# A change to a kernel

A Trainium2 kernel in raw Bass. Each change is traced through the code before it is run; then its result is given, and at the end why.

## The inputs

From the reference program:

~~~python
kernel_name = 'mk_xattn_ffn_d1_seqx_r4_185b08'
~~~

The reference program's inputs, by name, type and shape:

~~~text
x: float32 [8, 512, 256]
ctx_1024: float32 [8, 512, 256]
fside_1xSxS2_0: float32 [1, 512, 512]
mask_BxS2_bk0: bool [8, 512]
L0_xattn_in_proj_w: float32 [768, 256]
L0_xattn_in_proj_b: float32 [768]
L0_xattn_out_proj_w: float32 [256, 256]
L0_xattn_out_proj_b: float32 [256]
L0_ffn_w_gate: float32 [704, 256]
L0_ffn_w_up: float32 [704, 256]
L0_ffn_w_down: float32 [256, 704]
~~~

## The kernel

This version passes the check below. Parts that the changes do not touch are left out, as marked.

~~~python
from contextlib import ExitStack
import concourse.bass as bass
from concourse import mybir
P = 128
F32 = mybir.dt.float32
F32R = mybir.dt.float32r
U32 = mybir.dt.uint32
U8 = mybir.dt.uint8
ALU = mybir.AluOpType
ACT = mybir.ActivationFunctionType
AX = mybir.AxisListType
H, D = 16, 16
BLOCK = 16
MASKED = -(2.0 ** 100)
BIG = 3.0e38
LN_EPS = 1e-5
MIN_SCALE = 1e-12
MAGIC = 1.5 * 2.0 ** 22
TIE_DOWN = 1.0 + 2.0 ** -22
def xattn_ffn(nc, x, ctx, bias, mask, w_in, b_in, w_out, b_out, w_gate, w_up, w_down, out):
    B, S, E = x.shape
    I = w_gate.shape[0]
    NT = S // P
    EC = E // P
    SC = S // P
    TILES = 32
    UNIT = 8
    ROWS = B * NT
    IC = -(-I // P)
    ILAST = I - (IC - 1) * P
    NXB, NHB = E // BLOCK, I // BLOCK
    SCALE = float(D) ** -0.5
    assert (S, E, EC, NT) == (512, 256, 2, 4) and 2 * I <= 3 * 512
    x_v = x.rearrange("b (t p) e -> p (b t) e", p=P)
    out_v = out.rearrange("b (t p) e -> p (b t) e", p=P)
# ... lines 36 to 38 left out
    with cx:
        def sb(name, shape, dt=F32):
            return cx.enter_context(nc.sbuf_tensor(name, shape, dt))
        def sem(name):
            return cx.enter_context(nc.semaphore(name))
# ... lines 44 to 51 left out
        def cut(*shape):
            n = 1
            for s in shape:
                n *= s
            a = att[:, used[0]:used[0] + n]
            used[0] += n
            assert used[0] <= att.shape[1], used[0]
            names = "abcd"[:len(shape)]
            if len(shape) == 1:
                return a
            return a.rearrange(f"p ({' '.join(names)}) -> p {' '.join(names)}",
                               **{k: s for k, s in zip(names[1:], shape[1:])})
        RING = 8
# ... lines 65 to 76 left out
        row_sum = cut(EC, NT * 8)
        inv_sum = cut(NT * 8)
        inv_exp = cut(NT, 8, D)
        inv_T = cut(S)
        w_inT = cut(EC, 3 * E)
# ... lines 82 to 105 left out
        GU = 2 * I
        w_guT = cut(EC, GU)
        w_dnT = cut(IC, E)
        QW = 2 * IC * E + 2 * I
# ... lines 110 to 134 left out
        psum = cx.enter_context(nc.psum_tensor("psum", [P, 8, 512], F32))
        ps_score, ps_T, ps_O, ps_misc = psum[:, 0:3, :], psum[:, 3:6, :], psum[:, 6, :], psum[:, 7, :]
        PV_AT = (0, 2, 4, 5)
        T_LAG = 5
        TAKE_LAG = 5
# ... lines 140 to 158 left out
        v_ready, v_taken = sem("v_ready"), sem("v_taken")
        r_ready, r_taken = sem("r_ready"), sem("r_taken")
        o_ready, o_taken = sem("o_ready"), sem("o_taken")
        q_high, q_low = sem("q_high"), sem("q_low")
# ... lines 163 to 169 left out
        xbo_ready = sem("xbo_ready")
        inv_step, inv_ready = sem("inv_step"), sem("inv_ready")
        oT_ready = sem("oT_ready")
        stats2_step, meanvar2_ready = sem("stats2_step"), sem("meanvar2_ready")
# ... lines 174 to 188 left out
        def wait(eng, s, value):
            if isinstance(value, int) and value <= 0:
                return
            eng.wait_ge(s, value)
        def batches(eng, body):
            body(0)
            with eng.Fori(1, B - 1) as b:
                body(b)
            body(B - 1)
        def plain(eng):
            eng.sem_inc(waited, 1)
        def is_first(b):
            return isinstance(b, int) and b == 0
        def is_last(b):
            return isinstance(b, int) and b == B - 1
        def tile_of(j):
            u, jj = j // UNIT, j % UNIT
            return u, u // 2, u % 2, (u // 2) * 2 + jj // 4, jj % 4
        def bank_of(j):
            j = j % TILES
            return (j % 3 if j < 30 else j - 30), {0: 2, 1: 2, 2: 5}.get(j, 3)
        def row_tiles(n):
            return range(-2, 6), (6, ROWS - 2), range(ROWS - 2, ROWS + 4)
        def ffn_loop(eng, step):
            first, (lo, hi), last = row_tiles(0)
            for n in first:
                step(n, n % 2)
            with eng.Fori(lo // 2, hi // 2) as pair:
                step(pair * 2, 0)
                step(pair * 2 + 1, 1)
            for n in last:
                step(n, n % 2)
        def live(m):
            return not isinstance(m, int) or 0 <= m < ROWS
        def one(m):
            return bass.ds(m, 1)
        @block.sync
        def _(sp):
# ... lines 227 to 230 left out
            with nc.allow_non_contiguous_dma(reason="biases, 4 bytes a row"):
                sp.dma_start(b_qk[:, :], b_in[0:2 * E].rearrange("(c p) -> p c", p=P)).then_inc(small_in, 16)
            sp.dma_start(bv_bc, b_in[2 * E:3 * E].rearrange("(o e) -> o e", o=1).to_broadcast([P, E])).then_inc(small_in, 16)
            sp.dma_start(bo_bc, b_out.rearrange("(o e) -> o e", o=1).to_broadcast([P, E])).then_inc(small_in, 16)
            sp.dma_start(mask_u8[:, :], mask[0:1, :].to_broadcast([P, S])).then_inc(mask_in, 16)
            for h in range(2):
                sp.dma_start(bias_m[:, 2 * h:2 * h + 2, :], bias_v[:, 2 * h:2 * h + 2, :]).then_inc(bias_in[h], 16)
            sp.dma_start(x1[:, NT:ROWS, :], x_v[:, NT:ROWS, :]).then_inc(xrest_in, 16)
            def stack(n_oct, o, n_tiles_free):
                wait(sp, q_low, n_oct)
                plain(sp)
                wait(sp, score_ready, n_tiles_free)
                plain(sp)
                for j in range(4):
                    rows = slice(32 * j, 32 * j + 32)
# ... lines 246 to 248 left out
                wait(sp, k_low, n_oct)
                plain(sp)
                for j in range(4):
                    rows = slice(32 * j, 32 * j + 32)
# ... lines 253 to 255 left out
            stack(1, 0, 0)
            def body(b):
                if not is_last(b):
                    nb = b + 1
                    wait(sp, tp_ready, 4 * b + 4)
                    plain(sp)
                    sp.dma_start(ctx_n[:, :, :], ctx_v[:, one(nb)].rearrange("p o t e -> p (o t) e")).then_inc(ctx_in, 16)
                    wait(sp, maskneg_ready, b + 1)
                    plain(sp)
                    sp.dma_start(mask_u8[:, :], mask[one(nb), :].to_broadcast([P, S])).then_inc(mask_in, 16)
                stack(2 * b + 2, 1, b * 2 * TILES)
                if not is_last(b):
                    stack(2 * b + 3, 0, b * 2 * TILES + TILES)
                    for h in range(2):
                        sp.wait_ge(biased, b * 2 * TILES + TILES + (2 * h + 2) * UNIT)
                        plain(sp)
                        sp.dma_start(bias_m[:, 2 * h:2 * h + 2, :], bias_v[:, 2 * h:2 * h + 2, :]).then_inc(bias_in[h], 16)
            batches(sp, body)
            sp.wait_ge(oT_ready, 2 * B)
            sp.wait_ge(o_ready, 2 * B)
            for g, w in enumerate((w_gate, w_up)):
                if g == 0:
                    sp.wait_ge(g_pad, 1)
                sp.dma_start(w_gu_nat[:, g, 0:IC - 1, :], w[0:(IC - 1) * P, :].rearrange("(c p) e -> p c e", p=P)).then_inc(g_in, 16)
                sp.dma_start(w_gu_nat[0:ILAST, g, IC - 1, :], w[(IC - 1) * P:I, :]).then_inc(g_in, 16)
            sp.dma_start(w_dn_nat[:, :, :], w_down.rearrange("(c p) n -> p c n", p=P)).then_inc(g_in, 16)
            def step(n, par):
                m = n - 4
                if live(m):
                    wait(sp, fout_ready, m + 1)
                    plain(sp)
                    sp.dma_start(out_v[:, one(m), :].rearrange("p o e -> p (o e)"), f_out[:, par, :]).then_inc(stored[par], 16)
            ffn_loop(sp, step)
            for par in range(2):
                sp.wait_ge(stored[par], 16 * (ROWS // 2))
        @block.gpsimd
        def _(pool):
            pool.memset(ident[:, :], 0.0).then_inc(const_step, 1)
            pool.memset(eps_t[:, :], LN_EPS).then_inc(const_step, 1)
            pool.memset(neg_half[:, :], -0.5).then_inc(const_step, 1)
            pool.wait_ge(const_step, 3)
            pool.affine_select(out=ident[:, :], in_=ident[:, :], compare_op=ALU.not_equal, fill=1.0,
                               base=0, pattern=[[-1, P]], channel_multiplier=1).then_inc(ident_ready, 1)
            pool.memset(vpad, 0.0).then_inc(vpad_zero, 1)
            def rstd_of(n_batch):
                pool.wait_ge(meanvar_ready, 4 * n_batch)
                pool.tensor_tensor(var_eps[:, :], mean_var[:, :, 1], eps_t[:, :], ALU.add).then_inc(vareps_step, 1)
                pool.wait_ge(vareps_step, n_batch)
                pool.tensor_tensor(rstd[:, :], var_eps[:, :], neg_half[:, :], ALU.pow).then_inc(rstd_ready, 1)
            def rstd2_of(b):
                pool.wait_ge(meanvar2_ready, 4 * (b + 1))
                pool.tensor_tensor(var_eps2[:, :], mean_var_b[:, :, 1], eps_t[:, :], ALU.add).then_inc(vareps2_step, 1)
                pool.wait_ge(vareps2_step, b + 1)
                pool.tensor_tensor(rstd2[:, bass.ds(b * NT, NT)], var_eps2[:, :], neg_half[:, :], ALU.pow).then_inc(rstd2_ready, 1)
                pool.wait_ge(rstd2_ready, b + 1)
            def add_bo(b):
                pool.wait_ge(xn_ready, 4 * (b + 1))
                rows = x1[:, bass.ds(b * NT, NT), :]
                pool.tensor_tensor(rows, rows, bo_bc.unsqueeze(1).to_broadcast([P, NT, E]), ALU.add).then_inc(xbo_ready, 1)
            def lows(n_oct):
                pool.wait_ge(q_high, n_oct)
                pool.tensor_tensor(ql[:, :, :], q32, qh[:, :, :].bitcast(F32), ALU.subtract).then_inc(q_low, 1)
                pool.wait_ge(k_high, n_oct)
                pool.tensor_tensor(kl[:, :], k32, kh[:, :].bitcast(F32), ALU.subtract).then_inc(k_low, 1)
            def bias_of(b):
                pool.wait_ge(maskneg_ready, b + 1)
                for tt in range(NT):
                    pool.wait_ge(bias_in[tt // 2], 16 * (b + 1))
                    pool.tensor_tensor(bias_m[:, tt, :], bias_m[:, tt, :], mask_neg, ALU.add).then_inc(bias_ready, 1)
            rstd_of(1)
            bias_of(0)
            lows(1)
            pool.wait_ge(small_in, 48)
            add_bo(0)
            def body(b):
                lows(2 * b + 2)
                if not is_last(b):
                    rstd_of(b + 2)
                    add_bo(b + 1)
                if not is_first(b):
                    rstd2_of(b - 1)
                if not is_last(b):
                    lows(2 * b + 3)
                    bias_of(b + 1)
            batches(pool, body)
            pool.wait_ge(oT_ready, 2 * B)
            pool.wait_ge(o_ready, 2 * B)
            for g in range(2):
                last = pool.memset(w_gu_nat[:, g, IC - 1, :], 0.0)
            last.then_inc(g_pad, 1)
            rstd2_of(B - 1)
            def fp4_round(y, t, ready, n_ready, done, n_step):
                pool.wait_ge(ready, n_ready)
                plain(pool)
                pool.tensor_scalar(t, t, 1.0, MAGIC, ALU.max, ALU.mult).then_inc(p_step, 1)
                pool.wait_ge(p_step, n_step + 1)
                pool.tensor_tensor(y, y, t, ALU.add).then_inc(p_step, 1)
                pool.wait_ge(p_step, n_step + 2)
                return pool.tensor_tensor(y, y, t, ALU.subtract).then_inc(done, 1)
            fp4_round(wq, wt, gw_y, 1, gw_q, 0)
            pool.wait_ge(gw_q, 1)
            pool.tensor_tensor(wq.rearrange("p (n k) -> p n k", k=BLOCK), wq.rearrange("p (n k) -> p n k", k=BLOCK),
                               w_s.unsqueeze(2).to_broadcast([P, QW // BLOCK, BLOCK]), ALU.mult).then_inc(gw_q, 1)
            base = 2
            def step(n, par):
                def steps(m_x, m_h):
                    mx = min(max(m_x, 0), ROWS) if isinstance(m_x, int) else m_x
                    mh = min(max(m_h, 0), ROWS) if isinstance(m_h, int) else m_h
                    return mx * 3 + mh * 2 + base
                m = n - 1
                if live(m):
                    fp4_round(f_hy[:, 1 - par, :], f_ht[:, 1 - par, :], fhy_ready, m + 1, fhr_ready, steps(n + 2, n - 1))
                m = n + 2
                if live(m):
                    y, t = f_xy[:, par, :], f_xt[:, par, :]
                    fp4_round(y, t, fy_ready, m + 1, p_step, steps(n + 2, n))
                    pool.wait_ge(p_step, steps(n + 2, n) + 3)
                    wait(pool, fxT_ready, m - 1)
                    pool.tensor_tensor(f_xq[:, par, :].rearrange("p (n k) -> p n k", k=BLOCK), y.rearrange("p (n k) -> p n k", k=BLOCK),
                                       f_xs[:, par, :].unsqueeze(2).to_broadcast([P, NXB, BLOCK]), ALU.mult).then_inc(fxq_ready, 1)
            ffn_loop(pool, step)
        @block.scalar
        def _(act):
            def maskneg(b):
                act.wait_ge(mask_in, 16 * (b + 1))
                wait(act, bias_ready, 4 * b)
                act.activation(mask_neg, mask_u8[:, :], ACT.Copy, scale=MASKED).then_inc(maskneg_ready, 1)
            def take_T(bp, i):
                act.wait_ge(tp_ready, 4 * bp + i + 1)
                dst = (xnT, ctxT)[i // 2][:, i % 2, :]
                act.activation(dst, psum[:, 4 + i, :] if is_first(bp) else ps_misc, ACT.Copy).then_inc(tp_taken, 1)
            def take_q(n, o, parities=(0, 1)):
                act.wait_ge(q_ready, n + 1)
                wait(act, q_low, n)
                for r in parities:
                    last = act.activation(q32[:, r, :], ps_misc, ACT.Identity, bias=b_q4[:, o, r:r + 1],
                                          scale=parity4[:, r:r + 1])
                if 1 in parities:
                    last.then_inc(q_taken, 1)
            def take_k(n, o):
                act.wait_ge(k_ready, n + 1)
                wait(act, k_low, n)
                act.activation(k32, ps_misc, ACT.Identity, bias=b_qk[:, EC + o:EC + o + 1]).then_inc(k_taken, 1)
# ... lines 399 to 406 left out
            def period(b, o):
                first, last = is_first(b), is_last(b)
                n = 2 * b + o
                t0 = n * TILES
                for j in range(TILES):
                    u, half, r, tt, k = tile_of(j)
                    jj = j % UNIT
                    slot = j % RING
                    act.wait_ge(biased, t0 + j + 1)
                    act.activation(prob[:, slot, :], prob[:, slot, :], ACT.Exp, bias=neg_max[:, slot:slot + 1], scale=-1.0,
                                   accum_out=row_sum[:, o, tt * 8 + 2 * k + r:tt * 8 + 2 * k + r + 1]).then_inc(exp_ready, 1)
                    take_prob(b, o, j - TAKE_LAG, t0 + j - TAKE_LAG)
                    if (u, jj) in ((0, 3), (0, 4)) and (o == 0 or not last):
                        take_q(n + 1, 1 - o, [jj - 3])
                    if (u, jj) == (0, 7) and (o == 0 or not last):
                        take_k(n + 1, 1 - o)
                    if (u, jj) == (1, 1) and not (first and o == 0):
                        take_r(n - 1)
                    if o == 0 and not last:
                        if (u, jj) in ((2, 1), (2, 7), (3, 1), (3, 3)):
                            take_T(b + 1, ((2, 1), (2, 7), (3, 1), (3, 3)).index((u, jj)))
                    if o == 1 and not last and (u, jj) == (1, 5):
                        maskneg(b + 1)
            def take_prob(b, o, j, i):
                if j % 2 == 0 or (isinstance(i, int) and i < 0):
                    return
                jm = j % TILES
                u, half, r, tt, k = tile_of(jm)
                act.wait_ge(T_ready, i + 1)
                units = (i - jm % UNIT) // UNIT if isinstance(i, int) else (2 * b + o) * 4 + (j - jm) // UNIT + u
                wait(act, pv_ready, units - 1)
                act.activation(probT[:, u % 2, k, :, (tt % 2) * P:(tt % 2) * P + P],
                               ps_T[:, bank_of(jm)[0], :].rearrange("p (c t) -> p c t", c=SC), ACT.Copy).then_inc(T_odd, 1)
            def take_r(n):
                act.wait_ge(r_ready, n + 1)
                wait(act, oT_ready, n)
                act.activation(inv_T, ps_misc, ACT.Copy).then_inc(r_taken, 1)
            def body(b):
                period(b, 0)
                period(b, 1)
            batches(act, body)
            for j in range(TAKE_LAG):
                take_prob(B, 0, j - TAKE_LAG, 2 * B * TILES + j - TAKE_LAG)
            take_r(2 * B - 1)
            for i in range(3):
                act.wait_ge(gwT_ready, i + 1)
                if i < 2:
                    act.activation(w_guT[:, i, :], ps_gu[:, 0:GU], ACT.Copy).then_inc(gwT_taken, 1)
                else:
                    act.activation(w_dnT[:, 0:IC - 1, :].rearrange("p c e -> p (c e)"), ps_gu[:, 0:(IC - 1) * E], ACT.Copy).then_inc(gwT_taken, 1)
                    act.activation(w_dnT[0:ILAST, IC - 1, :], ps_gu[0:ILAST, (IC - 1) * E:IC * E], ACT.Copy).then_inc(gwT_taken, 1)
            def step(n, par):
                m = n + 1
                if live(m):
                    act.wait_ge(fxT_ready, m + 1)
                    wait(act, fgu_ready, m - 1)
                    act.activation(f_xqT[:, 1 - par, :, :].rearrange("p c t -> p (c t)"), ps_x[:, 0:E], ACT.Copy).then_inc(fxT_taken, 1)
                m = n - 3
                if live(m):
                    act.wait_ge(fhT_ready, m + 1)
                    wait(act, fdn_ready, m - 1)
                    act.activation(f_hqT[:, 1 - par, 0:IC - 1, :].rearrange("p c t -> p (c t)"), ps_h[:, 0:(IC - 1) * P], ACT.Copy)
                    act.activation(f_hqT[0:ILAST, 1 - par, IC - 1, :], ps_h[0:ILAST, (IC - 1) * P:IC * P], ACT.Copy).then_inc(fhT_taken, 1)
                m = n
                if live(m):
                    act.wait_ge(fgu_ready, m + 1)
                    wait(act, fh_ready, m - 1)
                    act.activation(f_sil[:, par, :], ps_gu[:, 0:I], ACT.Silu).then_inc(fsil_ready, 1)
            ffn_loop(act, step)
        @block.vector
        def _(dve):
            def layernorm_stats(bp, tiles=(0, 1, 2, 3)):
                for tt in tiles:
                    dve.bn_stats(stats[:, tt, :], x1[:, one(bp * NT + tt), :].rearrange("p o e -> p (o e)")).then_inc(stats_step, 1)
                if NT - 1 not in tiles:
                    return
                wait(dve, rstd_ready, bp)
                for tt in range(NT):
                    dve.wait_ge(stats_step, bp * NT + tt + 1)
                    plain(dve)
                    dve.bn_aggr(mean_var[:, tt, :], stats[:, tt, :]).then_inc(meanvar_ready, 1)
            def layernorm_apply(bp):
                dve.wait_ge(rstd_ready, bp + 1)
                dve.wait_ge(meanvar_ready, 4 * bp + 4)
                wait(dve, tp_ready, 4 * bp)
                for tt in range(NT):
                    dve.tensor_scalar(xn[:, tt, :], x1[:, one(bp * NT + tt), :].rearrange("p o e -> p (o e)"), mean_var[:, tt, 0:1],
                                      rstd[:, tt:tt + 1], ALU.subtract, ALU.mult).then_inc(xn_ready, 1)
            def high_q(n, o_prev, n_stacked):
                dve.wait_ge(q_taken, n + 1)
                wait(dve, stacked[o_prev], n_stacked)
                dve.tensor_copy(qh[:, :, :], q32).then_inc(q_high, 1)
            def high_k(n):
                dve.wait_ge(k_taken, n + 1)
                dve.tensor_copy(kh[:, :], k32).then_inc(k_high, 1)
            def take_v(n, o, heads=(0, 1)):
                dve.wait_ge(v_ready, n + 1)
                wait(dve, pv_ready, 4 * (n - 1))
                src = ps_misc.rearrange("p (c k r d) -> p r c k d", c=SC, r=2, d=D)
                bv = bv_bc[:, o * P:(o + 1) * P].rearrange("p (k r d) -> p r k d", r=2, d=D)
                dst = vpad[:, o].rearrange("p c (k r) m -> p r c k m", r=2)
                for r in heads:
                    last = dve.tensor_tensor(dst[:, r, :, :, r * D:(r + 1) * D], src[:, r],
                                             bv[:, r].unsqueeze(1).to_broadcast([P, SC, 4, D]), ALU.add)
                if 1 in heads:
                    last.then_inc(v_taken, 1)
            def inverse_sums(n, o):
                dve.wait_ge(exp_ready, (n + 1) * TILES)
                dve.reciprocal(inv_sum, row_sum[:, o, :]).then_inc(inv_step, 1)
                dve.wait_ge(inv_step, n + 1)
                wait(dve, r_ready, n)
                dve.tensor_copy(inv_exp.rearrange("p t h d -> p (t h) d"),
                                inv_sum.unsqueeze(2).to_broadcast([P, NT * 8, D])).then_inc(inv_ready, 1)
            def normalise(n, o):
                dve.wait_ge(r_taken, n + 1)
                dve.wait_ge(pv_ready, 4 * (n + 1))
                dve.tensor_tensor(oT[:, o, :], ps_O, inv_T, ALU.mult).then_inc(oT_ready, 1)
            def take_out(b, i, src):
                dve.wait_ge(o_ready, 2 * b + i + 1)
                dve.wait_ge(xbo_ready, b + 1)
                rows = x1[:, bass.ds(b * NT + 2 * i, 2), :].rearrange("p t e -> p (t e)")
                dve.tensor_tensor(rows, src, rows, ALU.add).then_inc(o_taken, 1)
            def out_stats(b, i):
                dve.wait_ge(o_taken, 2 * b + i + 1)
                plain(dve)
                for s in range(2):
                    dve.bn_stats(stats2[:, s, :], x1[:, one(b * NT + 2 * i + s), :].rearrange("p o e -> p (o e)")).then_inc(stats2_step, 1)
                for s in range(2):
                    dve.wait_ge(stats2_step, 4 * b + 2 * i + s + 1)
                    plain(dve)
                    dve.bn_aggr(mean_var_b[:, 2 * i + s, :], stats2[:, s, :]).then_inc(meanvar2_ready, 1)
                if i == 1:
                    dve.wait_ge(meanvar2_ready, 4 * (b + 1))
                    dve.tensor_copy(mean_var2[:, bass.ds(b * NT, NT), :], mean_var_b[:, :, :]).then_inc(mv2_copied, 1)
            def take_prob(b, o, j, i):
                if j % 2 == 1 or (isinstance(i, int) and i < 0):
                    return
                jm = j % TILES
                u, half, r, tt, k = tile_of(jm)
                dve.wait_ge(T_ready, i + 1)
                units = (i - jm % UNIT) // UNIT if isinstance(i, int) else (2 * b + o) * 4 + (j - jm) // UNIT + u
                wait(dve, pv_ready, units - 1)
                dve.tensor_copy(probT[:, u % 2, k, :, (tt % 2) * P:(tt % 2) * P + P],
                                ps_T[:, bank_of(jm)[0], :].rearrange("p (c t) -> p c t", c=SC)).then_inc(T_even, 1)
            dve.wait_ge(ident_ready, 1)
            for r in range(2):
                dve.tensor_reduce(parity[:, r:r + 1], ident.rearrange("p (k r d) -> p r k d", r=2, d=D)[:, r], op=ALU.add,
                                  axis=AX.XY).then_inc(parity_ready, 1)
            dve.wait_ge(parity_ready, 2)
            dve.tensor_scalar(parity4[:, :], parity[:, :], SCALE, None, ALU.mult).then_inc(parity_ready, 1)
            dve.wait_ge(small_in, 48)
            dve.wait_ge(parity_ready, 3)
            for o in range(EC):
                last = dve.tensor_scalar(b_q4[:, o, :], parity4[:, :], b_qk[:, o:o + 1], None, ALU.mult)
            last.then_inc(bq_ready, 1)
            dve.wait_ge(x0_in, 16)
            layernorm_stats(0)
            dve.wait_ge(wT_ready, 1)
            dve.tensor_copy(w_inT.rearrange("p c e -> p (c e)"), psum[:, 0:3, :].rearrange("p b n -> p (b n)")).then_inc(wT_taken, 1)
            layernorm_apply(0)
            high_q(0, 0, 0)
            high_k(0)
            dve.wait_ge(vpad_zero, 1)
            take_v(0, 0)
            dve.wait_ge(xrest_in, 16)
            def period(b, o):
                first, last = is_first(b), is_last(b)
                n = 2 * b + o
                t0 = n * TILES
                for j in range(TILES):
                    u, half, r, tt, k = tile_of(j)
                    jj = j % UNIT
                    slot = j % RING
                    dve.wait_ge(score_ready, t0 + j + 1)
                    dve.wait_ge(bias_ready, 4 * b + tt + 1)
                    wait(dve, T_ready, t0 + j - RING + 1)
                    plain(dve)
                    dve.tensor_tensor_reduce(out=prob[:, slot, :], in0=ps_score[:, bank_of(j)[0], :], in1=bias_m[:, tt, :], scale=-1.0,
                                             scalar=BIG, op0=ALU.add, op1=ALU.min,
                                             accum_out=neg_max[:, slot:slot + 1]).then_inc(biased, 1)
                    take_prob(b, o, j - TAKE_LAG, t0 + j - TAKE_LAG)
                    if (u, jj) == (0, 5) and (o == 0 or not last):
                        high_q(n + 1, o, 512 * (b + 1))
                    if (u, jj) == (1, 0) and (o == 0 or not last):
                        high_k(n + 1)
                    if (u, jj) == (0, 4) and not (first and o == 0):
                        inverse_sums(n - 1, 1 - o)
                    if (u, jj) == (1, 4) and not (first and o == 0):
                        normalise(n - 1, 1 - o)
                    if (u, jj) in ((1, 6), (1, 7)) and (o == 0 or not last):
                        take_v(n + 1, 1 - o, [jj - 6])
                    if o == 0 and not last:
                        if (u, jj) in ((0, 0), (0, 1), (0, 2), (0, 3)):
                            layernorm_stats(b + 1, [jj])
                        if (u, jj) == (1, 1):
                            layernorm_apply(b + 1)
                    if o == 1 and (u, jj) == (0, 2):
                        wait(dve, rstd2_ready, b)
                    if o == 0 and not first and (u, jj) in ((2, 5), (3, 7)):
                        take_out(b - 1, u - 2, ps_misc)
                    if ((o, u, jj) == (0, 2, 7) and not first) or ((o, u, jj) == (1, 0, 1) and not first):
                        out_stats(b - 1, 0 if o == 0 else 1)
            def body(b):
                period(b, 0)
                period(b, 1)
            batches(dve, body)
            for j in range(TAKE_LAG):
                take_prob(B, 0, j - TAKE_LAG, 2 * B * TILES + j - TAKE_LAG)
            inverse_sums(2 * B - 1, 1)
            normalise(2 * B - 1, 1)
            for i in range(2):
                take_out(B - 1, i, ps_score[:, i, :])
                out_stats(B - 1, i)
            count = [0]
            def link(ins):
                ins.then_inc(f_step, 1)
                count[0] = count[0] + 1
                dve.wait_ge(f_step, count[0])
            def blocks(a):
                return a.rearrange("p (n k) -> p n k", k=BLOCK)
            def fp4_scale(v, y, t, am, sr, s):
                nb = am.shape[-1]
                link(dve.tensor_reduce(am, blocks(v), op=ALU.max, axis=AX.X, apply_absolute_value=True))
                dve.tensor_scalar(s, am, 1.0 / 6.0, MIN_SCALE, ALU.mult, ALU.max)
                link(dve.tensor_scalar(sr, am, TIE_DOWN / 6.0, MIN_SCALE, ALU.mult, ALU.max))
                link(dve.reciprocal(sr, sr))
                link(dve.tensor_tensor(blocks(y), blocks(v), sr.unsqueeze(2).to_broadcast([P, nb, BLOCK]), ALU.mult))
                return dve.tensor_scalar(t.bitcast(U32), y.bitcast(U32), 0x7F800000, None, ALU.bitwise_and)
            dve.wait_ge(g_in, 16 * 5)
            fp4_scale(wq, wq, wt, w_am, w_r, w_s).then_inc(gw_y, 1)
            weights_steps = count[0]
            X_STEPS, H_STEPS = 5, 4
            def step(n, par):
                def clip(m):
                    return min(max(m, 0), ROWS) if isinstance(m, int) else m
                count[0] = clip(n - 1) * H_STEPS + clip(n + 2) * X_STEPS + weights_steps
                m = n - 1
                if live(m):
                    dve.wait_ge(fsil_ready, m + 1)
                    wait(dve, fhy_ready, m)
                    ins = dve.tensor_tensor(f_h, f_sil[:, 1 - par, :], ps_gu[:, I:2 * I], ALU.mult)
                    ins.then_inc(fh_ready, 1)
                    dve.wait_ge(fh_ready, m + 1)
                    wait(dve, fhq_ready, m - 1)
                    fp4_scale(f_h, f_hy[:, 1 - par, :], f_ht[:, 1 - par, :], f_ham, f_hsr, f_hs[:, 1 - par, :]).then_inc(fhy_ready, 1)
                m = n - 2
                if live(m):
# ... lines 654 to 656 left out
                    dve.tensor_tensor(blocks(f_hq[:, par, :]), blocks(f_hy[:, par, :]),
                                      f_hs[:, par, :].unsqueeze(2).to_broadcast([P, nb, BLOCK]), ALU.mult).then_inc(fhq_ready, 1)
                m = n - 4
                if live(m):
                    dve.wait_ge(fdn_ready, m + 1)
                    if not (isinstance(m, int) and m < 2):
                        dve.wait_ge(stored[par], 8 * (m - par))
                    dve.tensor_tensor(f_out[:, par, :], ps_y[:, par, 0:E], x1[:, one(m), :].rearrange("p o e -> p (o e)"),
                                      ALU.add).then_inc(fout_ready, 1)
                m = n + 2
                if live(m):
                    if isinstance(m, int) and m == 0:
                        dve.wait_ge(rstd2_ready, B)
                        dve.wait_ge(mv2_copied, B)
# ... lines 671 to 673 left out
                    link(dve.tensor_scalar(f_xn, x1[:, one(m), :].rearrange("p o e -> p (o e)"),
                                           mean_var2[:, one(m), 0:1].rearrange("p o e -> p (o e)"), rstd2[:, one(m)], ALU.subtract, ALU.mult))
                    wait(dve, fxq_ready, m - 1)
                    fp4_scale(f_xn, f_xy[:, par, :], f_xt[:, par, :], f_xam, f_xsr, f_xs[:, par, :]).then_inc(fy_ready, 1)
            ffn_loop(dve, step)
        @block.tensor
        def _(pe):
            def transposes(out_, in_):
                return pe.transpose(out_, in_, ident[:, :])
            def make_T(bp, i, bank):
                if i < 2:
                    pe.wait_ge(xn_ready, 4 * bp + 4)
                else:
                    pe.wait_ge(ctx_in, 16 * (bp + 1))
                src = (xn, ctx_n)[i // 2]
                for tt in range(NT):
                    last = transposes(bank[:, tt * P:(tt + 1) * P], src[:, tt, (i % 2) * P:(i % 2 + 1) * P])
                last.then_inc(tp_ready, 1)
            def make_q(o, chunks=(0, 1)):
                for c in chunks:
                    last = pe.matmul(ps_misc, w_inT[:, c, o * P:(o + 1) * P], xnT[:, c, :], start=c == 0, stop=c == EC - 1)
                if 1 in chunks:
                    last.then_inc(q_ready, 1)
            def make_k(o, chunks=(0, 1)):
                for c in chunks:
                    last = pe.matmul(ps_misc, w_inT[:, c, E + o * P:E + (o + 1) * P], ctxT[:, c, :], start=c == 0, stop=c == EC - 1)
                if 1 in chunks:
                    last.then_inc(k_ready, 1)
            def make_v(o, tiles=(0, 1, 2, 3)):
                for s in tiles:
                    for c in range(EC):
                        last = pe.matmul(ps_misc[:, s * P:(s + 1) * P], ctxT[:, c, s * P:(s + 1) * P],
                                         w_inT[:, c, 2 * E + o * P:2 * E + (o + 1) * P], start=c == 0, stop=c == EC - 1)
                if SC - 1 in tiles:
                    last.then_inc(v_ready, 1)
            def make_r(n):
                pe.wait_ge(inv_ready, n + 1)
                for tt in range(NT):
                    last = transposes(ps_misc[:, tt * P:(tt + 1) * P], inv_exp[:, tt].rearrange("p h d -> p (h d)"))
                last.then_inc(r_ready, 1)
            def make_out(b, i, bank, parts=(0, 1)):
                pe.wait_ge(oT_ready, 2 * b + 2)
                for s in parts:
                    tt = 2 * i + s
                    for c in range(EC):
                        last = pe.matmul(bank[:, s * E:(s + 1) * E], oT[:, c, tt * P:(tt + 1) * P], w_outT[:, c, :],
                                         start=c == 0, stop=c == EC - 1)
                if 1 in parts:
                    last.then_inc(o_ready, 1)
            def transpose_prob(j, i):
                if isinstance(i, int) and i < 0:
                    return
                pe.wait_ge(exp_ready, i + 1)
                bank, back = bank_of(j)
                e = j - back
                wait(pe, T_even if e % 2 == 0 else T_odd, (i - back) // 2 + 1 if isinstance(i, int) else place["period"] * (TILES // 2) + e // 2 + 1)
                for c in range(SC):
                    last = transposes(ps_T[:, bank, c * P:(c + 1) * P], prob[:, j % RING, c * P:(c + 1) * P])
                last.then_inc(T_ready, 1)
            place = {}
            def values(o, u, c, units):
                half, r = u // 2, u % 2
                if c == 0:
                    pe.wait_ge(T_even, 4 * (units + 1))
                    pe.wait_ge(T_odd, 4 * (units + 1))
                for k in range(4):
                    last = pe.matmul(ps_O[32 * k:32 * k + 32, half * 2 * P:(half + 1) * 2 * P], vpad[:, o, c, 2 * k + r, :],
                                     probT[:, u % 2, k, c, :], start=(r == 0 and c == 0), stop=(r == 1 and c == SC - 1))
                if c == SC - 1:
                    last.then_inc(pv_ready, 1)
# ... lines 744 to 763 left out
            def period(b, o):
                first, last = is_first(b), is_last(b)
                n = 2 * b + o
                place["period"] = n
                t0 = n * TILES
                pe.wait_ge(stacked[o], 512 * (b + 1))
                for j in range(TILES):
                    u, half, r, tt, k = tile_of(j)
                    jj = j % UNIT
                    bank, back = bank_of(j)
                    wait(pe, biased, t0 + j - back + 1)
                    pe.matmul(ps_score[:, bank, :], q_stack[o][:, k, r, tt * P:(tt + 1) * P], k_stack[o][:, k, :],
                              start=True, stop=True).then_inc(score_ready, 1)
                    transpose_prob(j - T_LAG, t0 + j - T_LAG)
                    c = PV_AT.index(jj) if jj in PV_AT else None
                    if c is not None and not (first and o == 0 and u < 2):
                        pu, po = (u - 2) % 4, o if u >= 2 else 1 - o
                        units = 4 * n + u - 2
                        if c == 0 and pu == 0:
                            wait(pe, v_taken, n + 1)
                            wait(pe, oT_ready, n)
                        values(po, pu, c, units)
                    at = (u, jj)
                    if o == 0 or not last:
                        if at == (0, 1):
                            if o == 0:
                                pe.wait_ge(v_taken, n + 1)
                            elif not first:
                                pe.wait_ge(o_taken, 2 * b)
                            pe.wait_ge(tp_taken, 4 * b + 4 if o == 0 else 4 * b + 8)
                            make_q(1 - o, [0])
                        if at == (0, 3):
# ... lines 796 to 805 left out
                        if at == (1, 6):
                            make_v(1 - o, [2, 3])
                    if at == (1, 1) and not (first and o == 0):
                        if o == 0 or not last:
                            pe.wait_ge(k_taken, n + 2)
                        else:
                            pe.wait_ge(o_taken, 2 * b)
                        make_r(n - 1)
                    if o == 0 and not last:
                        if at == (2, 1):
                            pe.wait_ge(v_taken, n + 2)
# ... lines 817 to 824 left out
                        if at == (3, 4):
                            pe.wait_ge(tp_taken, 4 * b + 7)
                            make_T(b + 1, 3, ps_misc)
                    if o == 0 and not first:
                        if at == (2, 3):
                            pe.wait_ge(v_taken, n + 2)
                            if not last:
                                pe.wait_ge(tp_taken, 4 * b + 5)
                            make_out(b - 1, 0, ps_misc, [0])
                        if at == (2, 6):
                            make_out(b - 1, 0, ps_misc, [1])
                        if at == (3, 6):
                            if last:
                                pe.wait_ge(o_taken, 2 * b - 1)
                            else:
                                pe.wait_ge(tp_taken, 4 * b + 8)
                            make_out(b - 1, 1, ps_misc, [0])
                        if at == (3, 7):
                            make_out(b - 1, 1, ps_misc, [1])
            def body(b):
                period(b, 0)
                period(b, 1)
# ... lines 847 to 861 left out
            for c in range(EC):
                wait(pe, gwT_taken, c)
                for g in range(2):
                    for m in range(IC):
                        rows = P if m < IC - 1 else ILAST
                        col = g * I + m * P
                        for a, z in split_at_banks(col, rows):
                            last = pe.transpose(ps_gu[:, col + a:col + z], w_gu_nat[a:z, g, m, c * P:(c + 1) * P], ident[a:z, a:z]) \
                                if a == 0 else pe.matmul(ps_gu[:, col + a:col + z], w_gu_nat[:, g, m, c * P:(c + 1) * P], ident[:, a:z],
                                                         start=True, stop=True)
                last.then_inc(gwT_ready, 1)
            pe.wait_ge(gwT_taken, 2)
            for m in range(IC):
                rows = P if m < IC - 1 else ILAST
                for c in range(2):
                    last = pe.transpose(ps_gu[0:rows, m * E + c * P:m * E + (c + 1) * P], w_dn_nat[:, c, m * P:m * P + rows], ident[:, :])
            last.then_inc(gwT_ready, 1)
            def step(n, par):
# ... lines 880 to 887 left out
                if live(m):
                    pe.wait_ge(fhq_ready, m + 1)
                    wait(pe, fhT_taken, m)
                    for c in range(IC):
                        rows = P if c < IC - 1 else ILAST
                        last = transposes(ps_h[0:rows, c * P:(c + 1) * P], f_hq[:, 1 - par, c * P:c * P + rows])
                    last.then_inc(fhT_ready, 1)
                m = n
                if live(m):
                    if isinstance(m, int) and m == 0:
                        pe.wait_ge(gwT_taken, 4)
                    pe.wait_ge(fxT_taken, m + 1)
# ... lines 900 to 906 left out
                if live(m):
                    pe.wait_ge(fhT_taken, m + 1)
                    wait(pe, fout_ready, m - 1)
                    for c in range(IC):
                        rows = P if c < IC - 1 else ILAST
                        last = pe.matmul(ps_y[:, 1 - par, 0:E], f_hqT[0:rows, 1 - par, c, :], w_dnT[0:rows, c, :],
                                         start=c == 0, stop=c == IC - 1)
                    last.then_inc(fdn_ready, 1)
            ffn_loop(pe, step)
def split_at_banks(col, rows):
    to_bank = 512 - col % 512
    return [(0, rows)] if rows <= to_bank else [(0, to_bank), (to_bank, rows)]
_INS = ['x', 'ctx_1024', 'fside_1xSxS2_0', 'mask_BxS2_bk0', 'L0_xattn_in_proj_w', 'L0_xattn_in_proj_b',
        'L0_xattn_out_proj_w', 'L0_xattn_out_proj_b', 'L0_ffn_w_gate', 'L0_ffn_w_up', 'L0_ffn_w_down']
def kernel(**inputs):
# ... lines 922 to 927 left out
    for name in _INS:
        a = _np.ascontiguousarray(inputs[name])
        arrays[f"in_{name}_dram"] = a
        args.append(nc.dram_tensor(f"in_{name}_dram", a.shape, _mybir.dt.from_np(a.dtype), kind="ExternalInput").ap())
    shape = inputs['x'].shape
    args.append(nc.dram_tensor("out_0_dram", shape, _mybir.dt.float32, kind="ExternalOutput").ap())
# ... lines 934 to 937 left out
~~~

## The check

Each version is built for the chip and then run in the instruction-level simulator with its race detector on. The run must end, and the outputs must be finite and agree with the reference within bounds. A version can fail by a data race, a semaphore race, a deadlock, NaN or inf, wrong values, a read of memory that it has not written, or a refusal by the build. The simulator fills memory that was never written with NaN and refuses most reads of bytes that still belong to an earlier tile.

## Change 1, to the kernel above

~~~diff
--- before.py
+++ after.py
@@ -302,6 +302,12 @@
                 pool.tensor_tensor(var_eps[:, :], mean_var[:, :, 1], eps_t[:, :], ALU.add).then_inc(vareps_step, 1)
                 pool.wait_ge(vareps_step, n_batch)
                 pool.tensor_tensor(rstd[:, :], var_eps[:, :], neg_half[:, :], ALU.pow).then_inc(rstd_ready, 1)
+            def expand_inverse(n):
+                pool.wait_ge(inv_step, n + 1)
+                wait(pool, r_ready, n)
+                plain(pool)
+                pool.tensor_scalar(inv_exp.rearrange("p t h d -> p (t h) d"), inv_sum.unsqueeze(2).to_broadcast([P, NT * 8, D]),
+                                   1.0, None, ALU.mult).then_inc(inv_ready, 1)
             def rstd2_of(b):
                 pool.wait_ge(meanvar2_ready, 4 * (b + 1))
                 pool.tensor_tensor(var_eps2[:, :], mean_var_b[:, :, 1], eps_t[:, :], ALU.add).then_inc(vareps2_step, 1)
@@ -328,16 +334,21 @@
             pool.wait_ge(small_in, 48)
             add_bo(0)
             def body(b):
+                if not is_first(b):
+                    expand_inverse(2 * b - 1)
+                if not is_last(b):
+                    rstd_of(b + 2)
                 lows(2 * b + 2)
                 if not is_last(b):
-                    rstd_of(b + 2)
                     add_bo(b + 1)
+                expand_inverse(2 * b)
                 if not is_first(b):
                     rstd2_of(b - 1)
                 if not is_last(b):
                     lows(2 * b + 3)
                     bias_of(b + 1)
             batches(pool, body)
+            expand_inverse(2 * B - 1)
             pool.wait_ge(oT_ready, 2 * B)
             pool.wait_ge(o_ready, 2 * B)
             for g in range(2):
@@ -485,11 +496,11 @@
                     dve.wait_ge(stats_step, bp * NT + tt + 1)
                     plain(dve)
                     dve.bn_aggr(mean_var[:, tt, :], stats[:, tt, :]).then_inc(meanvar_ready, 1)
-            def layernorm_apply(bp):
+            def layernorm_apply(bp, tiles=(0, 1, 2, 3)):
                 dve.wait_ge(rstd_ready, bp + 1)
                 dve.wait_ge(meanvar_ready, 4 * bp + 4)
                 wait(dve, tp_ready, 4 * bp)
-                for tt in range(NT):
+                for tt in tiles:
                     dve.tensor_scalar(xn[:, tt, :], x1[:, one(bp * NT + tt), :].rearrange("p o e -> p (o e)"), mean_var[:, tt, 0:1],
                                       rstd[:, tt:tt + 1], ALU.subtract, ALU.mult).then_inc(xn_ready, 1)
             def high_q(n, o_prev, n_stacked):
@@ -512,11 +523,8 @@
                     last.then_inc(v_taken, 1)
             def inverse_sums(n, o):
                 dve.wait_ge(exp_ready, (n + 1) * TILES)
+                wait(dve, inv_ready, n)
                 dve.reciprocal(inv_sum, row_sum[:, o, :]).then_inc(inv_step, 1)
-                dve.wait_ge(inv_step, n + 1)
-                wait(dve, r_ready, n)
-                dve.tensor_copy(inv_exp.rearrange("p t h d -> p (t h) d"),
-                                inv_sum.unsqueeze(2).to_broadcast([P, NT * 8, D])).then_inc(inv_ready, 1)
             def normalise(n, o):
                 dve.wait_ge(r_taken, n + 1)
                 dve.wait_ge(pv_ready, 4 * (n + 1))
@@ -598,8 +606,8 @@
                     if o == 0 and not last:
                         if (u, jj) in ((0, 0), (0, 1), (0, 2), (0, 3)):
                             layernorm_stats(b + 1, [jj])
-                        if (u, jj) == (1, 1):
-                            layernorm_apply(b + 1)
+                        if (u, jj) in ((1, 2), (1, 5)):
+                            layernorm_apply(b + 1, (0, 1) if jj == 2 else (2, 3))
                     if o == 1 and (u, jj) == (0, 2):
                         wait(dve, rstd2_ready, b)
                     if o == 0 and not first and (u, jj) in ((2, 5), (3, 7)):
~~~

### Trace

1. The diff, hunk by hunk.
 - Hunk 1 adds `expand_inverse(n)` on gpsimd. It waits on `inv_step` and `r_ready`, reads `inv_sum`, writes `inv_exp` and increments `inv_ready`.
 - Hunk 2 reorders the gpsimd `body(b)`. `expand_inverse(2 * b - 1)` goes first, `rstd_of(b + 2)` moves ahead of `lows(2 * b + 2)`, and `expand_inverse(2 * b)` sits between `add_bo(b + 1)` and `rstd2_of(b - 1)`. A final `expand_inverse(2 * B - 1)` follows `batches`.
 - Hunk 3 gives `layernorm_apply` a `tiles` argument (`xn`, `xn_ready`).
 - Hunk 4 cuts `inverse_sums` on vector to the reciprocal, behind `wait(dve, inv_ready, n)`.
 - Hunk 5 moves `layernorm_apply(b + 1)` from (1,1) to two halves at (1,2) and (1,5).

2. Operands of the new instruction. `inv_exp` and `inv_sum` are both made by `cut(...)` from `att`. The same `att` slices were used by the vector copy, and the new gpsimd instruction has no PSUM operand. The Trainium skill's PSUM page bars GpSimd from PSUM only. Shapes: out is [P, 32, 16] and in is [P, 32] broadcast to [P, 32, 16], all fp32. Multiplying by 1.0 keeps the values. This closes.

3. Does `inv_sum` survive until gpsimd has read it? Reciprocal n waits `inv_ready >= n`, so expansions 0..n-1 have completed. For n = 0 the wait is skipped, and no earlier reader exists. The expansion waits `inv_step >= n + 1`, which is the reciprocal's own increment. `inv_exp` is guarded by `r_ready >= n`, so transposes 0..n-1 have finished reading it. PE still waits `inv_ready >= n + 1` in `make_r`. Both directions are ordered.

4. `rstd` after the move. `rstd_of(b + 2)` overwrites `rstd`; the earlier reader is `layernorm_apply(b)`. gpsimd has already executed `add_bo(b)`, whose `pool.wait_ge(xn_ready, 4 * (b + 1))` requires all four applies of batch b. At b = 0, `add_bo(0)` stands before `batches` and waits for 4. The write is ordered.

5. The halves of `layernorm_apply`. (1,2) gives `xn` tiles 0 and 1, (1,5) gives tiles 2 and 3, so `xn_ready` rises by 4 per batch as before. Both `add_bo` and `make_T` wait for `4 * bp + 4`. Each half first waits `rstd_ready >= b + 2`, produced by `rstd_of(b + 2)`. That needs `meanvar_ready >= 4(b + 2)`, issued at vector j = 3. Ahead of it on gpsimd stands `expand_inverse(2b - 1)`, which needs `inv_step >= 2b`, issued at j = 4 of period (b,0). Both come before j = 10, so there is no cycle in this place.

6. Batch 0 by hand.
 - gpsimd `body(0)`: `rstd_of(2)` needs `meanvar_ready` 8 (vector j = 3). `lows(2)` needs `q_high` 2 and `k_high` 2 (j = 5 and j = 8). `add_bo(1)` needs `xn_ready` 8 (j = 13).
 - `expand_inverse(0)` needs `inv_step` 1. In period (0,1), n = 1, `inverse_sums(0, 0)` runs at (0,4), j = 4. Vector reaches that: at j = 2, `wait(dve, rstd2_ready, 0)` returns without a wait because the value is the integer 0.
 - Then `lows(3)` needs `q_high` 3 (j = 5 of period (0,1)) and `bias_of(1)` needs the mask. The printed lines show no block in batch 0.

7. Batch 1, o = 0. gpsimd `expand_inverse(1)` needs `inv_step` 2, from `inverse_sums(1, 1)` at j = 4 of period (1,0), and `r_ready` 1 from `make_r(0)`. `rstd_of(3)` and `add_bo(2)` run if batch 1 is not the last. `lows(4)` needs `q_high` 4 and `k_high` 4, given at j = 5 and j = 8. gpsimd then stands at `expand_inverse(2)`: `pool.wait_ge(inv_step, 3)`.

8. Who raises `inv_step` to 3? Its only increment is the reciprocal in `inverse_sums`. The third call is n = 2, made by `inverse_sums(n - 1, 1 - o)` in period (1,1), where n = 3, under `(u, jj) == (0, 4)`, so at j = 4.

9. Can vector reach j = 4 of period (1,1)? At j = 1 it runs `out_stats(b - 1, 1)`, bringing `meanvar2_ready` to 4. At j = 2 it meets `if o == 1 and (u, jj) == (0, 2): wait(dve, rstd2_ready, b)` with b = 1, so it needs `rstd2_ready >= 1`. Could another place supply that? `rstd2_ready` is incremented only in `rstd2_of`. The first such call is `rstd2_of(b - 1)` in gpsimd `body(1)`, and the call `rstd2_of(B - 1)` comes after all batches.

10. The order inside gpsimd `body(1)` is `expand_inverse(2 * b)` and then `rstd2_of(b - 1)`. So `rstd2_of(0)` lies behind the wait for `inv_step >= 3`. Vector needs `rstd2_ready >= 1` at j = 2 before it can issue the reciprocal at j = 4 that raises `inv_step` to 3. Each engine has its own instruction stream, and these waits stand in program order on each, so neither can skip ahead. gpsimd waits for vector and vector waits for gpsimd.

11. Can some value of b avoid the circle? Inside the `Fori` b is not an integer, so `wait` always emits the wait. In the last batch b is B - 1. `batches` with its separate first and last bodies makes b = 1 occur in either the loop or the last body. For every b >= 1, `rstd2_ready` stands at b - 1 when vector asks for b. In the earlier version `rstd2_of(b - 1)` depended only on `lows(2b + 2)`, `add_bo(b + 1)` and `meanvar2_ready >= 4b`. All of these are produced at or before j = 1 of period (b,1), so that version had no such circle.

12. The remaining place is the tail. `expand_inverse(2 * B - 1)` follows `batches`, and the final `inverse_sums(2 * B - 1, 1)` follows the vector loop. It precedes the gpsimd waits on `oT_ready`, so it would be consistent if reached. Parts of PE `period` and of `stack` are left out, but no unseen PE or SP line can issue the vector reciprocal or the gpsimd `rstd2_of`.

13. Weighing: buffer reuse and operands close. The circle between `pool.wait_ge(inv_step, 2b + 1)` and `wait(dve, rstd2_ready, b)` first closes at b = 1 and does not depend on timing. No data or semaphore race was found ahead of it. The forecast is that the run stops for ever in the second batch, with vector at j = 2 of period (1,1).

Verdict before the run: it deadlocks (chance of passing: 2 in 100).

### Result

The version deadlocked.

~~~text
DeadlockException: Deadlock detected!
simulate(): machine quiescent with 31 timeline(s) still parked — deadlock:
  core 0 I-1334: parked on SemWait { wait: SyncWait { sync_type: semaphore, id: 117, ant_name: Some("biased"), wait_mode: sem_ge_reg, wait_value: None, wait_reg: Some("Activation_tmp_1331") }, receive_overhead_ns: 8 }
  core 0 I-257: parked on SemWait { wait: SyncWait { sync_type: semaphore, id: 136, ant_name: Some("q_low"), wait_mode: sem_ge_reg, wait_value: None, wait_reg: Some("SP_tmp_254") }, receive_overhead_ns: 0 }
  core 0 I-2905: parked on SemWait { wait: SyncWait { sync_type: semaphore, id: 156, ant_name: Some("rstd2_ready"), wait_mode: sem_ge_reg, wait_value: None, wait_reg: Some("DVE_DVE_batches_fori_2384_i_snap_2387") }, receive_overhead_ns: 11 }
  core 0 I-508: parked on SemWait { wait: SyncWait { sync_type: semaphore, id: 149, ant_name: Some("inv_step"), wait_mode: sem_ge_reg, wait_value: None, wait_reg: Some("Pool_tmp_504") }, receive_overhead_ns: 8 }
  core 0 I-5519: parked on SemWait { wait: SyncWait { sync_type: semaphore, id: 120, ant_name: Some("T_even"), wait_mode: sem_ge_reg, wait_value: None, wait_reg: Some("PE_tmp_5436") }, receive_overhead_ns: 29 }
[cut]
~~~

## Trying a fix

Step 10 found this circle: I-508 is Pool parked on `inv_step`, and I-2905 is DVE in its batch loop parked on `rstd2_ready`. Those waits belong to `expand_inverse(2 * b)` and (0, 2) of the odd period. `rstd2_of(b - 1)` must precede that expansion.

~~~diff
--- before.py
+++ after.py
@@ -342,7 +342,7 @@
                 if not is_last(b):
                     add_bo(b + 1)
-                expand_inverse(2 * b)
                 if not is_first(b):
                     rstd2_of(b - 1)
+                expand_inverse(2 * b)
                 if not is_last(b):
                     lows(2 * b + 3)
~~~

`rstd2_of(b - 1)` needs `meanvar2_ready` 4b, reached at j = 1 of period (b,1); it frees vector at j = 2, whose reciprocal at j = 4 frees the expansion. `lows(2 * b + 3)` needs j = 5 and j = 8, so its place still fits. Counts and space are unchanged. The remaining risk is a race or block in the moved expansion or split normalisation that the deadlock hid, perhaps through left-out PE lines. Chance of passing: 88 in 100.

The patched version passed the check.

The run confirms that the new order ends without deadlock, race or wrong values; the patched version was not run on a chip. It cures the circle: `rstd2_of(b - 1)` no longer waits behind the expansion. Nothing of the change is given up. Moving vector's `rstd2_ready` wait behind the reciprocal at j = 4 would also open the circle (not run), still before `out_stats` next rewrites `mean_var_b`, so the word "must" in the try is too strict.

## Why change 1 failed

The rule comes from the code: each engine executes its waits in program order, so an increment that another engine waits for must not stand behind a wait that can be met only after that other engine's wait has passed. Before the change vector did the expansion itself, so gpsimd never waited on `inv_step`.

A chip would hang too (not run): the Trainium skill's page on debugging hangs lists unsatisfiable semaphore waits as a cause.

The trace in hindsight. Steps 8 to 10 decided it: they found the single source of each of the two semaphores and set j = 2 against j = 4. One wording in step 11 is too narrow: in the earlier `body(b)`, `rstd_of(b + 2)` also stood ahead of `rstd2_of(b - 1)` in every batch but the last, so "only" is wrong. Its `meanvar_ready` is raised at j = 3 of period (b,0), so the conclusion of step 11 stands. The message prints registers, so the value b = 1 rests on the code. Step 12 set the left-out parts of PE `period` and `stack` aside soundly, because neither engine can issue the vector reciprocal or the gpsimd `rstd2_of`. The trace named no second fault, and the run showed none. Its closures of buffer reuse and of the split `layernorm_apply` fit the patched version, which keeps both.

To carry over. When work moves to another engine with a new wait, list every increment that engine issues later in program order, and check that the engine raising the awaited semaphore does not first wait on one of them, directly or through a further engine; try the first trip where a skipped zero wait becomes real.
